# A change to a kernel

A Trainium2 kernel in raw Bass. Each change is traced through the code before it is run; then its result is given, and at the end why.

## The inputs

From the reference program:

~~~python
kernel_name = 'mk_prb_d1_jaxref_r8_12c2d6'
~~~

The reference program's inputs, by name, type and shape:

~~~text
L0_attn_hidden_states: float32 [4, 512, 512]
L0_attn_Wq: float32 [4096, 512]
L0_attn_Wk: float32 [1024, 512]
L0_attn_Wv: float32 [1024, 512]
L0_attn_Wo: float32 [512, 4096]
L0_attn_Wg: float32 [4096, 512]
L0_attn_Win: float32 [32, 512]
L0_attn_dt_bias: float32 [32]
L0_attn_A_log_bias: float32 [32]
L0_attn_gnorm_w: float32 [128]
L0_ffn_router_w: float32 [512, 16]
L0_ffn_router_b: float32 [16]
L0_ffn_router_bias: float32 [16]
L0_ffn_ew1: float32 [16, 512, 128]
L0_ffn_eb1: float32 [16, 128]
L0_ffn_ew2: float32 [16, 512, 128]
L0_ffn_eb2: float32 [16, 128]
L0_ffn_ew3: float32 [16, 128, 512]
L0_ffn_eb3: float32 [16, 512]
L0_ffn_sw1: float32 [512, 256]
L0_ffn_sb1: float32 [256]
L0_ffn_sw2: float32 [512, 256]
L0_ffn_sb2: float32 [256]
L0_ffn_sw3: float32 [256, 512]
L0_ffn_sb3: float32 [512]
~~~

## The kernel

This version passes the check below. Parts that the changes do not touch are left out, as marked.

~~~python
from contextlib import ExitStack
import numpy as np
import concourse.bass as bass
from concourse import mybir
F32 = mybir.dt.float32
F32R = mybir.dt.float32r
I32 = mybir.dt.int32
ALU = mybir.AluOpType
ACT = mybir.ActivationFunctionType
AX = mybir.AxisListType
P = 128
HID = 512
KC = HID // P
H, KV, D = 32, 8, 128
HG = H // KV
# ... lines 16 to 18 left out
ROWS = B // HALVES
NT = ROWS * NCH
NTA = HALVES * NT
TOK = NT * P
E, GROUPS = 16, 4
EG = E // GROUPS
PICKS = 2
MT = NTA * PICKS + E
RMS_EPS = 1e-5
LN_EPS = 1e-5
MASKED = -1e30
LW = H + E
STEPS = KV * ROWS
HALF_PIECES = 6 + 14 * KV + 4
# ... lines 33 to 39 stand in the diff
          gdram, xnd, xts, coefd, rld, bdram, slotmap, part, osd, out):
    ctx = ExitStack()
    with ctx:
        place = {}
        def sb(name, shape, dt=F32):
            t = ctx.enter_context(nc.sbuf_tensor(name, shape, dt))
            place[name] = (nc.sbuf_base - 4 * int(np.prod(shape[1:])), shape)
            return t
        def as_f32(name):
            offset, shape = place[name]
            return nc.alloc_sbuf_tensor_at(name + "_f32", shape, F32, offset=offset)
        def pb(name):
            return ctx.enter_context(nc.psum_tensor(name, [P, 512], F32))
        gate = sb("gate", [P, HG, 512])
        yb = sb("yb", [P, NCH, 512])
        xnh = sb("xnh", [P, KC, TOK], F32R)
        xnl = sb("xnl", [P, KC, TOK], F32R)
        wqh = sb("wqh", [P, KC, 512], F32R)
        wql = sb("wql", [P, KC, 512], F32R)
        experts = nc.alloc_sbuf_tensor_at("experts", [P, E, 1024], F32, offset=place["gate"][0])
        acc = sb("acc", [P, NT, HID])
        coef = sb("coef", [P, 4, NT, H])
        negG = coef[:, 0]
        dt = coef[:, 1]
        wdec = coef[:, 2]
        cdec = coef[:, 3]
# ... lines 66 to 75 stand in the diff
        woh = sb("woh", [P, HG, 512], F32R)
        wol = sb("wol", [P, HG, 512], F32R)
        wkvh = sb("wkvh", [P, KC, 256], F32R)
        wkvl = sb("wkvl", [P, KC, 256], F32R)
        stage = sb("stage", [P, 2, 512])
        qh = sb("qh", [P, HG, 512], F32R)
        ql = sb("ql", [P, HG, 512], F32R)
        kh = sb("kh", [P, 512], F32R)
        kl = sb("kl", [P, 512], F32R)
        knh = sb("knh", [P, 3, P], F32R)
        knl = sb("knl", [P, 3, P], F32R)
        vh = sb("vh", [P, 512], F32R)
        vl = sb("vl", [P, 512], F32R)
        vf = sb("vf", [P, 512])
# ... lines 90 to 127 left out
        khf, klf, vhf, vlf, zhf, qhf, qlf, wghf, wglf = [
            as_f32(name) for name in ("kh", "kl", "vh", "vl", "zh", "qh", "ql", "wgh", "wgl")]
        gflat, rflat, yflat, gmflat = flat(gate), flat(rs), flat(yb), flat(gm)
# ... lines 131 to 147 left out
        def xtile(t):
            if t < NT:
                return acc[:, t, :]
            return gate[:, t - NT, :] if t < NT + 4 else yb[:, t - NT - 4, :]
# ... lines 152 to 159 left out
        m12 = gflat[:, 768:1280].rearrange("p (k t n) -> p k t n", k=PICKS, t=NTA)
# ... lines 161 to 166 left out
        qflat, lflat = flat(qhf), flat(qlf)
# ... lines 168 to 173 left out
        rr, bb, ee_ = [qflat[:, 1344 + i * 32:1376 + i * 32].rearrange("p (k t) -> p k t", k=PICKS)
                       for i in range(3)]
        ri = qflat[:, 1440:1472].bitcast(I32)
        rq = qflat[:, 1472:1504]
        prod = y2[:].rearrange("p (k t n) -> p k t n", k=PICKS, t=NTA)
        cmp_t = lflat[0:1, 0:(MT - E) * (E - 1)].rearrange("p (i e) -> p i e", i=MT - E)
        ef = lflat[0:1, 768:768 + MT - E]
# ... lines 181 to 185 left out
        w12h = [flat(qh)[:, j * 1024:(j + 1) * 1024] for j in range(2)]
        w12l = [flat(ql)[:, j * 1024:(j + 1) * 1024] for j in range(2)]
        w3h = [woh[:, j, :] for j in range(2)]
        w3l = [wol[:, j, :] for j in range(2)]
        xraw = [y2[:], st[:], vf[:], cosb[:]]
        mxh = [wkvh[:, 2 * j:2 * j + 2, :].rearrange("p a b -> p (a b)").rearrange("p (k n) -> p k n", k=KC)
               for j in range(2)]
        mxl = [wkvl[:, 2 * j:2 * j + 2, :].rearrange("p a b -> p (a b)").rearrange("p (k n) -> p k n", k=KC)
               for j in range(2)]
        mth = [gmflat[:, j * P:(j + 1) * P] for j in range(2)]
        mgs = [gmflat[:, 256 + j * P:256 + (j + 1) * P] for j in range(2)]
        mht = [gmflat[:, 512 + j * P:512 + (j + 1) * P] for j in range(2)]
        mhh = [vwh[:, j * P:(j + 1) * P] for j in range(4)]
        mhl = [vwl[:, j * P:(j + 1) * P] for j in range(4)]
# ... lines 200 to 206 stand in the diff
        LG = [SC, YI]
        TZ = [(zh, zl), (wfh, wfl), (vwh, vwl), (sth, stl)]
        TOU = [OU, YE, YI, SC]
        UP = [(PJ[0], PJ[1]), (TR, CS)]
        DN = [[OU, YE, YI, SC], [YI, SC, YI, SC]]
        MX, MU, MH, MO = [PJ[0], PJ[1]], [TR, CS], SC, [OU, YE]
        def sem(name):
            return ctx.enter_context(nc.semaphore(name))
        per_step = dict(
            proj=10, tr=2, score=4, cstate=3, yinter=3, yintra=4, ssq=4, oproj=4,
            vraw=1, ropehi=5, vhi=1, knhi=1, dec=4, expg=3, vwhi=3, whi=4, sthi=3, tanh=4, ysq=4, ssqc=4,
            rsln=1, rms=1, zhi=4,
            coef=1, roperd=5, rope=5, q3lo=1, knlo=1, wsc=4, wlo=4, vwlo=3, stt=3, stlo=3, yt=3, y=4, gated=4, u=4, z=4, accd=4,
            ropelo=4, vlo=1, gmask=4, zlo=4,
        )
        LAGGED = {"oproj", "rsln", "rms", "zhi", "z", "accd", "zlo"}
        S = {k: sem("s_" + k) for k in per_step}
# ... lines 224 to 227 left out
        x_in = [sem(f"x_in{j}") for j in range(XQ)]
# ... lines 229 to 232 left out
        br_out = sem("br_out")
# ... lines 234 to 248 left out
        xts_out = [sem(f"xts_out{j}") for j in range(4)]
# ... lines 250 to 270 left out
        rsoft = sem("rsoft")
        rexp = sem("rexp")
        rk_made = sem("rk_made")
        rk_done = sem("rk_done")
        rk_read = sem("rk_read")
        slots_made = sem("slots_made")
        sc_copied = sem("sc_copied")
        sc_out = sem("sc_out")
        idx_in = sem("idx_in")
        u_up = sem("u_up")
        u_act = sem("u_act")
        u_silu = sem("u_silu")
        u_mul = sem("u_mul")
        u_hi = sem("u_hi")
# ... lines 285 to 291 stand in the diff
        m12_hi = sem("m12_hi")
        m12_lo = sem("m12_lo")
        m3_hi = sem("m3_hi")
        m3_lo = sem("m3_lo")
        mx_tr = sem("mx_tr")
        mx_hi = sem("mx_hi")
        mx_lo = sem("mx_lo")
        m_up = sem("m_up")
        m_tanh = sem("m_tanh")
        m_gs = sem("m_gs")
        m_h = sem("m_h")
        m_ht = sem("m_ht")
        mh_hi = sem("mh_hi")
# ... lines 305 to 313 stand in the diff
        def value(name, s, half, k):
            n = per_step[name]
            if name in LAGGED:
                s = s + half
            return n * (s + 1) + k
        class At:
            def __init__(self, eng, s, half):
                self.eng, self.s, self.half = eng, s, half
            def wait(self, name, k):
                self.put(S[name], value(name, self.s, self.half, k))
            def before(self, name, k):
                self.put(S[name], value(name, self.s, self.half, k - per_step[name]))
            def put(self, semaphore, count):
                if self.eng is nc.sync:
                    hold(self.eng, semaphore, count)
# ... lines 329 to 332 left out
        def hold(eng, semaphore, count):
            eng.wait_ge(semaphore, count)
            eng.sem_inc(passed, 1)
        def end_phase(eng):
            eng.drain().then_inc(phase, 1)
            hold(eng, phase, 4)
# ... lines 339 to 349 left out
        def _(sp):
            for name, n in per_step.items():
                sp.sem_inc(S[name], n)
            sp.sem_inc(wsplit_lo, 2)
            sp.sem_inc(m12_lo, 2)
            sp.sem_inc(m3_lo, 2)
            sp.sem_inc(m_dn, 4)
            def piece(half, n, src):
                hold(sp, wsplit_lo, piece_base(half) + n[0] + 1)
                sp.dma_start(stage[:, n[1], 0:src.shape[-1]], src).then_inc(stg[n[1]], 16)
            xv = x.rearrange("h t p n -> p (h t) n")
            for j in range(XQ):
                if j < 4:
                    sp.dma_start(acc[:, 2 * j:2 * j + 2, :], xv[:, 2 * j:2 * j + 2, :]).then_inc(x_in[j], 16)
                else:
                    sp.dma_start((gate, yb)[j - 4][:], xv[:, 4 * j - 8:4 * j - 4, :]).then_inc(x_in[j], 16)
                if j == 0:
# ... lines 367 to 373 stand in the diff
                if t > NT:
                    hold(sp, xt_lo, t)
                    for k in range(2):
                        hi_lo = (qh, ql)[k]
                        sp.dma_start(xts[k, :, t - 1 - NT, :], plain(hi_lo[:, (t - 1) % 4, :])).then_inc(
                            xts_out[(t - 1) % 4], 16)
                if t < NTA:
                    hold(sp, xt_made, t + 1)
                    sp.dma_start(xnd[t], xring[t % 4]).then_inc(xn_out[t % 4], 16)
            hold(sp, br_lo, 1)
            sp.dma_start(bdram[:, 0, :], plain(brh)).then_inc(br_out, 16)
            sp.dma_start(bdram[:, 1, :], plain(brl)).then_inc(br_out, 16)
            for j in range(4):
                piece(0, (2 + j, j % 2), wq[0, j])
            hold(sp, gt_copied, 1)
            for t in range(NTA):
                sp.dma_start(gdram[t // NT, :, t % NT, :], gT[t % 4 * H:(t % 4 + 1) * H, t // 4, :]).then_inc(g_out, 16)
            hold(sp, rl_made, 1)
            sp.dma_start(rld, rlog.rearrange("p t n -> p (t n)")).then_inc(cf_out, 16)
            hold(sp, cf_made, 1)
            sp.dma_start(coefd, cfall[:, :, NT:NTA, :]).then_inc(cf_out, 16)
            for j in range(4):
                hold(sp, xn_out[j], 16 * 4)
            def attention(half):
                with sp.Fori(0, KV) as kv:
                    kvn = (kv + 1) % KV
                    for b in range(ROWS):
                        s = half * STEPS + kv * ROWS + b
                        at = At(sp, s, half)
                        def gload(c):
# ... lines 404 to 411 left out
                            src = gdram[bass.ds(half, 1), bass.ds(kv * HG, HG), b * NCH + c, :]
# ... lines 413 to 415 left out
                        def att_piece(j, src):
                            piece(half, (6 + kv * 14 + j, j % 2), src)
                        def row(w, k, j):
                            return w[bass.ds(k, 1), j].rearrange("o p n -> (o p) n")
                        if b == 0:
                            att_piece(0, row(wg, kv, 0))
                            att_piece(1, row(wg, kv, 1))
                            hold(sp, g_out, 16 * NTA)
                            hold(sp, phase, 4)
                            gload(0)
                            gload(1)
                            att_piece(2, row(wg, kv, 2))
                            att_piece(3, row(wg, kv, 3))
                            gload(2)
                            att_piece(4, row(wo, kv, 0))
                            att_piece(5, row(wo, kv, 1))
                            gload(3)
                        else:
                            gload(0)
                            gload(1)
                            att_piece(6, row(wo, kv, 2))
                            att_piece(7, row(wo, kv, 3))
# ... lines 438 to 441 left out
                            att_piece(10, row(wq, kv + 1, 0))
                            att_piece(11, row(wq, kv + 1, 1))
                            att_piece(12, row(wq, kv + 1, 2))
                            att_piece(13, row(wq, kv + 1, 3))
# ... lines 446 to 448 left out
            def shared_bias(half):
                hold(sp, br_out, 48)
# ... lines 451 to 457 left out
            hold(sp, cf_out, 32)
            hold(sp, u_up, u_count(0, 0))
            sp.dma_start(rlg.rearrange("p t n -> p (t n)"), rld).then_inc(rt_in, 16)
            sp.dma_start(rtb, rtab.partition_broadcast(P)).then_inc(rt_in, 16)
            for blk in range(2):
                hold(sp, u_up, u_count(0, 2 * blk + 1))
                for j in range(4):
                    hold(sp, xts_out[j], 16 * 4)
                for k in range(2):
                    src = xts[k, :, blk * NCH:(blk + 1) * NCH, :].rearrange("p t (k n) -> p k t n", k=KC)
                    for kc in range(KC):
                        dst = plain((xnh, xnl)[k][:, kc, blk * L:(blk + 1) * L])
                        sp.dma_start(dst.rearrange("p (t n) -> p t n", t=NCH), src[:, kc]).then_inc(xn_in[blk], 16)
                if blk == 0:
                    shared_bias(0)
            for j in range(4):
                piece(1, (2 + j, j % 2), wq[0, j])
            hold(sp, u_add, 8)
            sp.dma_start(part.rearrange("t p n -> p t n"), acc[:]).then_inc(part_out, 16)
            hold(sp, part_out, 16)
            sp.dma_start(acc[:], xv[:, NT:NTA, :]).then_inc(x1_in, 16)
            attention(1)
# ... lines 480 to 486 stand in the diff
                hold(sp, m3_lo, k + 1)
                sp.dma_start(raw3[par], row[:, 1024:1536]).then_inc(m3_in[par], 16)
            def load_bias(bias, k, four):
                hold(sp, m_dn, k + 1)
                sp.dma_start(plain(mb12[four]), bias[:, 0:256]).then_inc(mb_in[four], 16)
                sp.dma_start(plain(mb3[four]), bias[:, 256:768]).then_inc(mb_in[four], 16)
            at.before("u", 4)
            load_up(0)
            load_up(1)
            at.before("expg", 3)
            at.before("gmask", 4)
            for e in range(2):
                load_down(wm[e], e, e)
# ... lines 500 to 505 left out
            hold(sp, u_up, u_count(1, 3))
            for e in range(2, E):
                load_down(wm[e], e, e % 2)
                load_bias(bdram[e], e, e % 4)
                if e + 2 < E:
                    if e + 2 == E - 4:
                        hold(sp, u_down, 2 * NT)
                    load_up(e + 2)
            hold(sp, slots_made, 1)
            with sp.Fori(E // 4, MT // 4) as q:
                for j in range(4):
                    k = q * 4 + j
                    e = sp.value_load(etab[0:1, bass.ds(k, 1)], min_val=0, max_val=E - 1)
                    load_down(wm[bass.ds(e, 1), :, :].rearrange("o p n -> (o p) n"), k, j % 2)
# ... lines 520 to 525 stand in the diff
            for t in range(NT):
                hold(sp, cb, NT + t + 1)
                sp.dma_start(out[1, t], acc[:, t, :]).then_inc(out_done, 16)
            sp.wait_ge(out_done, 16 * NTA)
        @block.gpsimd
        def _(pool):
            g = nc.gpsimd
            made = [0]
            def link(ins):
                made[0] += 1
# ... lines 536 to 545 stand in the diff
                                 pattern=[[-1, P]], channel_multiplier=1))
            link(g.affine_select(out=upper[:], in_=upper[:], compare_op=ALU.is_ge, fill=0.0, base=0,
                                 pattern=[[1, P]], channel_multiplier=-1))
            link(g.affine_select(out=amask[:], in_=amask[:], compare_op=ALU.is_ge, fill=MASKED, base=0,
                                 pattern=[[1, P]], channel_multiplier=-1))
            assert made[0] <= CONSTS
            pool.sem_inc(const_made, CONSTS - made[0])
            def split_lo(half, n, hi_out, lo_out):
                pool.wait_ge(wsplit_hi, piece_base(half) + n[0] + 1)
                g.tensor_tensor(lo_out, stage[:, n[1], 0:lo_out.shape[-1]], hi_out.bitcast(F32), ALU.subtract).then_inc(wsplit_lo, 1)
            for t in range(NTA):
                if t % NT == 0:
                    pool.wait_ge(ln_rstd, t // NT + 1)
                if t >= 4:
                    pool.wait_ge(xn_out[t % 4], 16 * (t // 4))
                    pool.wait_ge(xt_tr, t - 3)
                g.tensor_scalar(xring[t % 4], xtile(t), mv[:, t, 0:1], rstd[:, t:t + 1], ALU.subtract,
                                ALU.mult).then_inc(xt_made, 1)
# ... lines 564 to 570 left out
            pool.wait_ge(br_out, 48)
# ... lines 572 to 577 left out
            def attention(half):
                with pool.Fori(0, KV) as kv:
                    for b in range(ROWS):
                        s = half * STEPS + kv * ROWS + b
                        at = At(pool, s, half)
                        def w_lo(j, hi_out, lo_out):
                            split_lo(half, (6 + kv * 14 + j, j % 2), hi_out, lo_out)
# ... lines 585 to 616 left out
                                weight_lo(2)
                            elif j == 2:
                                gmasked(1)
                        for c in range(NCH - 1):
                            z_lo(pool, at, c + 1)
                            if c < 2:
                                gmasked(c + 2)
                            if b == 1:
                                for j in (2 * c, 2 * c + 1):
                                    if j < 2:
                                        w_lo(8 + j, wkvflat(wkvh, j), wkvflat(wkvl, j))
                                    else:
                                        w_lo(8 + j, wqh[:, j - 2, :], wql[:, j - 2, :])
                            elif half == 1 and c == 2:
# ... lines 631 to 642 stand in the diff
                for i in range(4):
                    o = slice(i * PW, (i + 1) * PW)
                    split_lo(half, (n0 + i, i % 2), wgfh[:, o], wgfl[:, o])
                for c in range(NCH):
                    z_lo(pool, at, c, *TZ[c])
                at.wait("zlo", 4)
            def h_lo(half, f):
                pool.wait_ge(u_hi, u_count(half, f))
                g.tensor_tensor(HL[f], gm[:, f % 2, :], HH[f].bitcast(F32), ALU.subtract).then_inc(u_lo, 1)
            attention(0)
            flush(0)
            h_lo(0, 0)
            g.memset(yb[:], 0.0).then_inc(cleared, 1)
            h_lo(0, 1)
            g.memset(rs[:], 1.0).then_inc(cleared, 1)
            h_lo(0, 2)
            h_lo(0, 3)
            for j in range(4):
                split_lo(1, (2 + j, j % 2), wqh[:, j, :], wql[:, j, :])
            pool.wait_ge(slots_made, 1)
            attention(1)
            flush(1)
            def gather_x(k):
# ... lines 666 to 672 stand in the diff
            for k in range(4):
# ... lines 674 to 695 stand in the diff
            def split_hi(half, n, hi_out):
                act.wait_ge(stg[n[1]], ((piece_base(half) + n[0] - n[1]) // 2 + 1) * 16)
                a.activation(hi_out, stage[:, n[1], 0:hi_out.shape[-1]], ACT.Copy).then_inc(wsplit_hi, 1)
            for dst, src in ((cosb[:], cos), (sinb[:], sin), (dtbb[:], dtb.partition_broadcast(P)),
                             (nA[:], alog.partition_broadcast(P)), (rbb[:], rb.partition_broadcast(P)),
                             (rbiasb[:], rbias.partition_broadcast(P)), (gn[:], gnw), (b1t[:], b1), (b2t[:], b2),
                             (orderb[:], order.partition_broadcast(P))):
                act.dma_start(dst, src).then_inc(const_in, 16)
            act.wait_ge(const_in, 16 * CONST_DMAS)
            act.wait_ge(const_made, CONSTS)
            a.activation(onesr[:], ones[:], ACT.Copy)
            a.activation(gn[:], gn[:], ACT.Copy, scale=0.5).then_inc(aseq, 1)
            a.activation(b1t[:], b1t[:], ACT.Copy, scale=0.5).then_inc(aseq, 1)
            a.activation(nA[:], nA[:], ACT.Exp).then_inc(aseq, 1)
# ... lines 710 to 712 left out
            for r in range(HALVES):
# ... lines 714 to 716 left out
                for t in range(r * NT, (r + 1) * NT):
                    act.wait_ge(xt_tr, t + 1)
                    if t >= NT + 4:
                        act.wait_ge(xts_out[t % 4], 32)
# ... lines 721 to 735 left out
            for j in range(4):
                act.wait_ge(xts_out[j], 64)
# ... lines 738 to 750 left out
            def attention(half):
                with act.Fori(0, KV) as kv:
                    for b in range(ROWS):
                        s = half * STEPS + kv * ROWS + b
                        at = At(act, s, half)
                        def w_hi(j, hi_out):
                            split_hi(half, (6 + kv * 14 + j, j % 2), hi_out)
# ... lines 758 to 785 left out
                        def silu_gate(c):
# ... lines 787 to 789 left out
                            a.activation(gate[:, c, :], PJ[c % 2][:], ACT.Tanh, scale=0.5).then_inc(S["tanh"], 1)
# ... lines 791 to 869 left out
            act.wait_ge(rsoft, 1)
            a.activation(sm, sm, ACT.Exp).then_inc(rexp, 1)
            h_hi(0, 1)
            for f in (2, 3):
                h_act(0, f)
                h_hi(0, f)
            act.wait_ge(u_down, NT)
            for j in range(4):
                split_hi(1, (2 + j, j % 2), wqh[:, j, :])
            act.wait_ge(cleared, 2)
            attention(1)
            flush(1)
            later = {}
            def load_number(k):
# ... lines 884 to 890 stand in the diff
                act.wait_ge(m12_lo, k + 1)
                a.activation(w12h[k % 2], raw, ACT.Copy).then_inc(m12_hi, 1)
            def w3_hi(k):
                act.wait_ge(m3_in[k % 2], 16 * (k // 2 + 1))
                a.activation(w3h[k % 2], raw3[k % 2], ACT.Copy).then_inc(m3_hi, 1)
            def x_hi(k):
                act.wait_ge(mx_tr, k + 1)
                a.activation(mxh[k % 2], MX[k % 2][:].rearrange("p (k n) -> p k n", k=KC), ACT.Copy).then_inc(mx_hi, 1)
# ... lines 899 to 909 stand in the diff
            h_hi(1, 1)
            w12_hi(0)
            h_act(1, 2)
            h_hi(1, 2)
            w12_hi(1)
            h_act(1, 3)
            h_hi(1, 3)
            x_hi(0)
            x_hi(1)
            At(act, 2 * STEPS, 1).wait("oproj", 4)
            w3_hi(0)
            act.wait_ge(u_lo, u_count(1, 3))
            act.wait_ge(slots_made, 1)
            for i in range(MT):
                if E <= i + 3 < MT:
                    load_number(i + 3)
                act.wait_ge(m_up, i + 1)
                if i >= 2:
                    act.wait_ge(m_gs, i - 1)
                a.activation(mth[i % 2], MU[i % 2][:, 0:P], ACT.Tanh, scale=0.5).then_inc(m_tanh, 1)
                if i + 2 < MT:
                    x_hi(i + 2)
                act.wait_ge(m_ht, i + 1)
                a.activation(mhh[i % 4], MH[:, 0:P], ACT.Copy, scale=0.5).then_inc(mh_hi, 1)
                if i + 2 < MT:
                    w12_hi(i + 2)
                if i:
# ... lines 937 to 946 stand in the diff
                nc.tensor.matmul(out_, a_hi, b_hi, start=first, stop=False)
                nc.tensor.matmul(out_, a_hi, b_lo, start=False, stop=False)
                return nc.tensor.matmul(out_, a_lo, b_hi, start=False, stop=last)
            pe.wait_ge(const_made, CONSTS)
            pe.wait_ge(const_in, 16 * CONST_DMAS)
            def turn_rows(t):
                pe.wait_ge(xt_made, t + 1)
                if t >= 2:
                    pe.wait_ge(xt_lo, t - 1)
                for k in range(KC):
                    ins = nc.tensor.transpose(PJ[t % 2][:, k * P:(k + 1) * P], xring[t % 4][:, k * P:(k + 1) * P],
                                              ident[:])
                ins.then_inc(xt_tr, 1)
# ... lines 960 to 992 left out
            def attention(half):
                with pe.Fori(0, KV) as kv:
                    for b in range(ROWS):
                        s = half * STEPS + kv * ROWS + b
# ... lines 997 to 1000 left out
                        def weights(n):
                            pe.wait_ge(wsplit_lo, piece_base(half) + kv * 14 + 6 + n + 2)
# ... lines 1003 to 1173 left out
            def turn_x(k):
                pe.wait_ge(mx_in[k % 4], 16 * (k // 4 + 1))
# ... lines 1176 to 1181 left out
            def expert_up(i):
                pe.wait_ge(mx_lo, i + 1)
                pe.wait_ge(m12_lo, i + 1 + 2)
                pe.wait_ge(mb_in[i % 4], 32 * (i // 4 + 1))
# ... lines 1186 to 1192 left out
                nc.tensor.matmul(bank, onesr[0:2, :], mb12[i % 4], start=False, stop=True).then_inc(m_up, 1)
# ... lines 1194 to 1198 left out
            def expert_down(i):
                pe.wait_ge(mh_lo, i + 1)
                pe.wait_ge(m3_lo, i + 1 + 2)
                if i >= 2:
                    pe.wait_ge(m_ev, i - 1)
# ... lines 1204 to 1218 left out
            for i in range(MT):
                expert_up(i)
                if i + 2 < MT:
# ... lines 1222 to 1225 left out
            expert_down(MT - 1)
        @block.vector
        def _(dve):
            v = nc.vector
            n = [0]
            dve.wait_ge(const_made, CONSTS)
            dve.wait_ge(const_in, 16 * CONST_DMAS)
            def link(ins):
                n[0] += 1
                ins.then_inc(dseq, 1)
                dve.wait_ge(dseq, n[0])
            def bc(ap, shape, axis):
                return ap.unsqueeze(axis).broadcast_to(shape)
            def stats(t):
                dve.wait_ge(x_in[t // 2 if t < NT else t // 4 + 2], 16)
# ... lines 1241 to 1248 left out
            def low_parts(t):
                dve.wait_ge(xt_hi, t + 1)
                if t >= NT + 4:
                    dve.wait_ge(xts_out[t % 4], 32)
# ... lines 1253 to 1277 left out
            link(v.tensor_scalar(dd, zz, -1.0, None, ALU.mult))
# ... lines 1279 to 1293 left out
            link(v.tensor_tensor(ll, ll, ee, ALU.mult))
            link(v.tensor_tensor(ll, ll, dd, ALU.mult))
            link(v.scalar_tensor_tensor(cf[1], zz, 0.0, ll, ALU.max, ALU.add))
            link(v.tensor_scalar(gg, cf[1], -1.0, None, ALU.mult))
            v.tensor_tensor(gg, gg, bc(nA[:], [P, NTA, H], 1), ALU.mult).then_inc(g_made, 1)
# ... lines 1299 to 1302 left out
            v.tensor_scalar(cf[0], gc3, -1.0, None, ALU.mult).then_inc(gcum_made, 1)
# ... lines 1304 to 1308 left out
            link(v.tensor_tensor(cf[2], cf[2], cf[1], ALU.mult))
# ... lines 1310 to 1312 left out
            def late_z(at, c):
                at.wait("rms", 1)
                at.before("u", c + 1)
                v.scalar_tensor_tensor(yb[:, c, :], yb[:, c, :], gn[:, 0:1], rs[:, c, :], ALU.mult,
                                       ALU.mult).then_inc(S["z"], 1)
# ... lines 1318 to 1321 left out
            def attention(half):
                with dve.Fori(0, KV) as kv:
                    for b in range(ROWS):
                        s = half * STEPS + kv * ROWS + b
# ... lines 1326 to 1328 left out
                        def rope(i, bank):
# ... lines 1330 to 1344 left out
                            v.tensor_tensor(t1[:], PJ[bank][:], cosb[:], ALU.mult)
                            v.tensor_tensor(t2[0:hd, slot, :], PJ[bank][hd:D, :], sinb[0:hd, :], ALU.mult)
                            v.tensor_tensor(t2[hd:D, slot, :], PJ[bank][0:hd, :], sinb[hd:D, :],
                                            ALU.mult).then_inc(S["roperd"], 1)
                            at.wait("roperd", i + 1)
                            v.tensor_tensor(t2[:, slot, :], t1[:], t2[:, slot, :], ALU.add).then_inc(S["rope"], 1)
                        def weigh(c):
                            at.wait("score", c + 1)
                            at.wait("dec", c + 1)
                            for h in range(HG):
                                hs = slice(h * P, (h + 1) * P)
                                ins = v.scalar_tensor_tensor(gm[:, c % 2, hs], SC[:, hs], head(1, c, h),
                                                             gm[:, c % 2, hs], ALU.mult, ALU.mult)
                            ins.then_inc(S["wsc"], 1)
                        def vw_lo(c):
                            at.wait("vwhi", c + 1)
                            for h in range(HG):
                                hs = slice(h * P, (h + 1) * P)
                                ins = v.scalar_tensor_tensor(vwl[:, hs], vf[:, c * P:(c + 1) * P], head(2, c, h),
                                                             vwh[:, hs].bitcast(F32), ALU.mult, ALU.subtract)
                            ins.then_inc(S["vwlo"], 1)
                        v.tensor_copy(hcoef[:, b], coef[:, :, b * NCH:(b + 1) * NCH, bass.ds(kv * HG, HG)]).then_inc(
                            S["coef"], 1)
                        at.wait("coef", 1)
                        def gated(c):
                            at.wait("tanh", c + 1)
                            v.scalar_tensor_tensor(gate[:, c, :], gate[:, c, :], 1.0, PJ[c % 2][:], ALU.add,
                                                   ALU.mult).then_inc(S["gated"], 1)
# ... lines 1373 to 1391 left out
                        for c in range(NCH):
# ... lines 1393 to 1403 left out
                            if c < 3:
# ... lines 1405 to 1407 left out
                                else:
                                    at.wait("sthi", c)
                                    at.wait("stt", c)
                                    for h in range(HG):
                                        hs = slice(h * P, (h + 1) * P)
                                        ins = v.scalar_tensor_tensor(st[:, hs], st[:, hs], head(3, c, h),
                                                                     CS[:, hs], ALU.mult, ALU.add)
                                    ins.then_inc(S["stt"], 1)
                            if c:
                                at.wait("yinter", c)
                                at.wait("expg", c)
                                v.tensor_tensor(yb[:, c, :], YE[:], yb[:, c, :], ALU.mult).then_inc(S["yt"], 1)
# ... lines 1420 to 1433 left out
                        for c in range(NCH):
# ... lines 1435 to 1440 left out
                            v.tensor_tensor(yv, yv, gate[:, :, c * P:(c + 1) * P], ALU.mult).then_inc(S["u"], 1)
# ... lines 1442 to 1449 left out
            def h_mul(half, f):
                gv = gm[:, f % 2, :]
                dve.wait_ge(u_act, u_count(half, f))
                v.scalar_tensor_tensor(gv, gv, 1.0, t2[:, f % 2, :], ALU.add, ALU.mult).then_inc(u_silu, 1)
                dve.wait_ge(u_silu, u_count(half, f))
                v.scalar_tensor_tensor(gv, UP[f % 2][1][:], b2t[:, f % 2:f % 2 + 1], gv, ALU.add,
                                       ALU.mult).then_inc(u_mul, 1)
# ... lines 1457 to 1461 left out
            def best_two(first, second, vals, m, rest, work):
                shape = [P, NTA, m]
                left = vals
                for i, pick in enumerate((first, second)):
                    link(v.tensor_reduce(mx1[:, :, 0], left, AX.X, ALU.max))
                    link(v.tensor_tensor(work, left, mx1.broadcast_to(shape), ALU.is_equal))
                    link(v.tensor_tensor(work, work, bc(orderb[:, 0:m], shape, 1), ALU.mult))
                    link(v.tensor_reduce(mx1[:, :, 0], work, AX.X, ALU.max))
                    link(v.tensor_tensor(pick, work, mx1.broadcast_to(shape), ALU.is_equal))
                    if i == 0:
                        link(v.scalar_tensor_tensor(rest, pick, MASKED, vals, ALU.mult, ALU.add))
# ... lines 1473 to 1477 left out
            def route_groups():
# ... lines 1479 to 1481 left out
                link(v.tensor_tensor(sc_, sm, rcp1.broadcast_to([P, NTA, E]), ALU.mult))
# ... lines 1483 to 1487 left out
                link(v.tensor_scalar(keep, keep, -MASKED, MASKED, ALU.mult, ALU.add))
# ... lines 1489 to 1495 left out
            def over_picks(t):
                return t.unsqueeze(1).broadcast_to([P, PICKS, NTA, E])
            def route_slots():
# ... lines 1499 to 1514 left out
                link(v.tensor_tensor(cmp_e, ntl.unsqueeze(1).broadcast_to([P, E, E]),
                                     below.rearrange("p (e k) -> p e k", e=E), ALU.mult))
                summed(base_e, cmp_e)
                link(v.tensor_tensor(end_e, base_e, ntl, ALU.add))
                link(v.tensor_tensor(prod, m12, over_picks(pos), ALU.mult))
# ... lines 1520 to 1522 left out
                for table, result in ((base_e, bb), (numbers, ee_)):
                    for k in range(PICKS):
                        ins = v.tensor_tensor(prod[:, k], m12[:, k], table.unsqueeze(1).broadcast_to([P, NTA, E]),
                                              ALU.mult)
                    link(ins)
                    summed(result, prod)
                link(v.tensor_tensor(prod, m12, over_picks(sc_), ALU.mult))
                summed(gates[:].rearrange("p (t k) -> p k t", k=PICKS), prod)
# ... lines 1531 to 1536 left out
                link(v.scalar_tensor_tensor(bflat, rq, 1.0, bflat, ALU.min, ALU.mult))
                link(v.tensor_tensor(bflat, bflat, eflat, ALU.add))
                link(v.scalar_tensor_tensor(bflat, rflat2, float(MT), bflat, ALU.mult, ALU.add))
                link(v.scalar_tensor_tensor(bflat, rq, float(1 - P * MT), bflat, ALU.mult, ALU.add))
                link(v.tensor_copy(slots[:].rearrange("p (t k) -> p k t", k=PICKS), bb))
                link(v.tensor_tensor(cmp_t, tileno[0:1, 0:MT - E].unsqueeze(2).broadcast_to([1, MT - E, E - 1]),
                                     end_e[0:1, 0:E - 1].unsqueeze(1).broadcast_to([1, MT - E, E - 1]), ALU.is_ge))
                summed(ef, cmp_t)
                v.tensor_copy(etab[:, E:MT], ef).then_inc(slots_made, 1)
# ... lines 1546 to 1576 left out
            def w12_low(k):
                dve.wait_ge(m12_hi, k + 1)
                if k < E:
                    raw = experts[:, k, :]
                else:
                    raw = experts[:, bass.ds(later[k], 1), :].rearrange("p o n -> p (o n)")
                v.tensor_tensor(w12l[k % 2], raw, plain(w12h[k % 2]), ALU.subtract).then_inc(m12_lo, 1)
# ... lines 1584 to 1592 left out
            for i in range(MT):
                if E <= i + 3 < MT:
                    load_number(i + 3)
                dve.wait_ge(m_tanh, i + 1)
                v.scalar_tensor_tensor(mgs[i % 2], mth[i % 2], 1.0, MU[i % 2][:, 0:P], ALU.add, ALU.mult).then_inc(
# ... lines 1598 to 1601 left out
                v.tensor_tensor(mht[i % 2], mgs[i % 2], MU[i % 2][:, P:2 * P], ALU.mult).then_inc(m_h, 1)
                if i + 2 < MT:
                    x_low(i + 2)
                dve.wait_ge(mh_hi, i + 1)
                v.scalar_tensor_tensor(mhl[i % 4], MH[:, 0:P], 0.5, plain(mhh[i % 4]), ALU.mult,
                                       ALU.subtract).then_inc(mh_lo, 1)
                if i + 2 < MT:
                    w12_low(i + 2)
                if i + 1 < MT:
                    w3_low(i + 1)
            def add_picked(t):
                if t < NT:
                    tile = partb[t]
                    dve.wait_ge(part_in, 16 * NT)
# ... lines 1616 to 1627 stand in the diff
_OUT = (HALVES, NT, P, HID)
def kernel(**inputs):
    import concourse.bacc as bacc
    from concourse.bass_utils import run_bass_kernel_spmd
    a = {k: np.asarray(w) for k, w in inputs.items()}
    att = {k[8:]: w for k, w in a.items() if k.startswith("L0_attn_")}
    ffn = {k[7:]: w for k, w in a.items() if k.startswith("L0_ffn_")}
    def by_group(w, n):
        return w.reshape(KV, n, KC, P).transpose(0, 2, 3, 1)
    inv = (np.float32(1.0) / np.float32(10000.0) ** (np.arange(0, D, 2, dtype=np.float32) / np.float32(D)))
    ang = inv.astype(np.float32)[:, None] * np.arange(L, dtype=np.float32)[None, :]
    cos, sin = np.cos(ang).astype(np.float32), np.sin(ang).astype(np.float32)
    def up(ws):
        w = ws.reshape(HID, 2, P).transpose(1, 0, 2)
        return w.reshape(2, KC, P, P).transpose(0, 2, 1, 3).reshape(2, P, HID)
    shared = np.concatenate([up(ffn["sw1"]), up(ffn["sw2"]), ffn["sw3"].reshape(2, P, HID)], axis=2)
    slice0 = np.concatenate([shared[0], np.zeros((P, HID), np.float32)], axis=1).reshape(1, P, KC, 512).transpose(0, 2, 1, 3)
    w12 = np.concatenate([ffn["ew1"], ffn["ew2"]], axis=2).reshape(E, KC, P, 2 * P).transpose(0, 2, 1, 3)
    wm = np.concatenate([w12.reshape(E, P, KC * 2 * P), ffn["ew3"]], axis=2)
    brow = np.concatenate([
        np.concatenate([ffn["eb1"], ffn["eb2"], ffn["eb3"]], axis=1),
        np.concatenate([np.zeros((1, 2 * P), np.float32), ffn["sb3"].reshape(1, HID)], axis=1)])
    rows = np.arange(E)
    rtab = np.concatenate([(rows + 1) * P, (rows[:, None] > rows[None, :]).reshape(-1), np.arange(MT)]).astype(np.float32)
    arrays = dict(
        x=att["hidden_states"].reshape(HALVES, NT, P, HID),
        wq=np.concatenate([by_group(att["Wq"], HG * D), slice0]),
        wg=by_group(att["Wg"], HG * D),
        wkv=np.concatenate([by_group(att["Wk"], D), by_group(att["Wv"], D)], axis=3)
        .reshape(KV, 2, 2, P, 2 * D).transpose(0, 1, 3, 2, 4).reshape(KV, 2, P, 4 * D),
        wo=att["Wo"].reshape(HID, KV, HG, D).transpose(1, 2, 3, 0),
        wlog=np.concatenate([att["Win"].T, ffn["router_w"]], axis=1).reshape(KC, P, LW).transpose(1, 0, 2),
        dtb=att["dt_bias"], alog=att["A_log_bias"], gnw=att["gnorm_w"].reshape(D, 1),
        order=np.arange(E, 0, -1).astype(np.float32),
        rb=ffn["router_b"], rbias=ffn["router_bias"],
        ws1=shared[1], wm=wm, brow=brow,
        b1=ffn["sb1"].reshape(2, P).T, b2=ffn["sb2"].reshape(2, P).T, rtab=rtab,
        cos=np.concatenate([cos, cos]), sin=np.concatenate([-sin, sin]),
    )
    nc = bacc.Bacc("TRN2", target_bir_lowering=False, num_devices=1)
    feed, args = {}, {}
    for name, w in arrays.items():
        w = np.ascontiguousarray(w)
        feed[f"in_{name}"] = w
        args[name] = nc.dram_tensor(f"in_{name}", w.shape, mybir.dt.from_np(w.dtype), kind="ExternalInput").ap()
    def scratch(name, shape, dt=F32):
        return nc.dram_tensor(name, shape, dt, kind="Internal").ap()
    args["gdram"] = scratch("decay_exponents", (HALVES, H, NT, P))
    args["xnd"] = scratch("normalised", (NTA, P, HID))
    args["xts"] = scratch("turned", (2, P, NT, HID))
# ... lines 1678 to 1686 stand in the diff
    return np.asarray(r.results[0]["out"]).reshape(B, L, HID)
~~~

## The check

Each version is built for the chip and then run in the instruction-level simulator with its race detector on. The run must end, and the outputs must be finite and agree with the reference within bounds. A version can fail by a data race, a semaphore race, a deadlock, NaN or inf, wrong values, a read of memory that it has not written, or a refusal by the build. The simulator fills memory that was never written with NaN and refuses most reads of bytes that still belong to an earlier tile.

## Change 1, to the kernel above

~~~diff
--- before.py
+++ after.py
@@ -33,7 +33,7 @@
 SECOND_BASE = 120
 PW = 3 * 512 // 4
 XQ = 6
-CONSTS = 15
+CONSTS = 17
 CONST_DMAS = 10
 RT = E + E * E + MT
 def build(nc, x, order, wq, wg, wkv, wo, wlog, dtb, alog, gnw, rb, rbias, ws1, wm, brow, b1, b2, rtab, cos, sin,
@@ -66,10 +66,10 @@
         hcoef = sb("hcoef", [P, ROWS, 4, NCH, HG])
         slots = sb("slots", [P, NTA * PICKS], I32)
         gates = sb("gates", [P, NTA * PICKS])
-        tokid = sb("tokid", [P, NTA], I32)
+        pairs = sb("pairs", [P, NTA * PICKS, 2], I32)
         sidx = sb("sidx", [P, 2 * PICKS], I32)
-        stok = sb("stok", [P, 2], I32)
-        idxt = sb("idxt", [P, MT], I32)
+        spair = sb("spair", [P, 2 * PICKS, 2], I32)
+        idxt = sb("idxt", [P, MT, 2], I32)
         etab = sb("etab", [1, MT], I32)
         wgh = sb("wgh", [P, KC, 512], F32R)
         wgl = sb("wgl", [P, KC, 512], F32R)
@@ -200,7 +200,7 @@
         mo = [rs[:, j, :] for j in range(4)]
         mb12 = [stl[0:2, 0:256], stl[0:2, 256:512], flat(knh)[0:2, 0:256], flat(knl)[0:2, 0:256]]
         mb3 = [t[0:2, j, :] for t in (woh, wol) for j in (2, 3)]
-        picked = [gate[:, j, :] for j in range(4)] + [qhf[:, j, :] for j in range(4)]
+        picked = [experts[:, t, :] for t in range(NTA)]
         partb = [t[:, j, :] for t in (wghf, wglf) for j in range(4)]
         PJ = [pb("PJ0"), pb("PJ1")]
         SC, TR, YI, YE, CS, OU = [pb(n) for n in ("SC", "TR", "YI", "YE", "CS", "OU")]
@@ -285,7 +285,6 @@
         u_lo = sem("u_lo")
         u_down = sem("u_down")
         u_add = sem("u_add")
-        m12_in = [sem(f"m12_in{j}") for j in range(4)]
         m3_in = [sem("m3_in0"), sem("m3_in1")]
         mb_in = [sem(f"mb_in{j}") for j in range(4)]
         mx_in = [sem(f"mx_in{j}") for j in range(4)]
@@ -305,9 +304,11 @@
         mh_lo = sem("mh_lo")
         m_dn = sem("m_dn")
         m_ev = sem("m_ev")
+        m12_in, m12_from = x_in, 16
         part_in = sem("part_in")
-        mo_out, mo_from = xts_out, 32 * 2
-        pk_in, pk_from = mx_in, 16 * (MT // 4)
+        mo_out = [sem(f"mo_out{j}") for j in range(4)]
+        pk_in = ([(done, 32 * (MT // 4)) for done in mb_in] + [(done, 16 * (MT // 2)) for done in m3_in]
+                 + [(done, m12_from + 16 * (E // 4)) for done in m12_in[0:2]])
         cb_one = sem("cb_one")
         cb = sem("cb")
         out_done = sem("out_done")
@@ -367,7 +368,7 @@
                     hold(sp, const_made, CONSTS)
                     sp.dma_start(wlraw, wlog).then_inc(wl_in, 16)
             sp.dma_start(brraw, brow).then_inc(br_in, 16)
-            sp.dma_start(slotmap.rearrange("(p i) o -> p (i o)", p=P), idxt[:]).then_inc(br_out, 16)
+            sp.dma_start(slotmap.rearrange("(p i) o -> p i o", p=P), idxt[:]).then_inc(br_out, 16)
             for j in range(2):
                 piece(0, (j, j % 2), wkv[0, j])
             for t in range(NTA + 1):
@@ -480,7 +481,7 @@
             shared_pieces(1)
             at = At(sp, 2 * STEPS, 1)
             hold(sp, sc_out, 16 * 4 * KV)
-            sp.dma_start(idxt[:], slotmap.rearrange("(p i) o -> p (i o)", p=P)).then_inc(idx_in, 16)
+            sp.dma_start(idxt[:], slotmap.rearrange("(p i) o -> p i o", p=P)).then_inc(idx_in, 16)
             def load_up(e):
                 sp.dma_start(experts[:, e, :], wm[e, :, 0:1024]).then_inc(m12_in[e % 4], 16)
             def load_down(row, k, par):
@@ -520,6 +521,12 @@
                     load_bias(bdram[bass.ds(e, 1), :, :].rearrange("o r n -> (o r) n"), k, j)
             for t in range(NT):
                 sp.dma_start(partb[t], part[t]).then_inc(part_in, 16)
+            for j in range(4):
+                hold(sp, mo_out[j], 16 * (MT // 4))
+            hold(sp, m12_lo, MT + 2)
+            results = osd[0:NTA * PICKS * P, :].rearrange("(t p k) n -> t p (k n)", p=P, k=PICKS)
+            for t in range(NTA):
+                sp.dma_start(experts[:, t, :], results[t]).then_inc(pk_in[t // 2][0], 16)
             for t in range(NT):
                 hold(sp, cb, t + 1)
                 sp.dma_start(out[0, t], partb[t]).then_inc(out_done, 16)
@@ -536,10 +543,13 @@
                 ins.then_inc(const_made, 1)
                 pool.wait_ge(const_made, made[0])
             link(g.memset(idxt[:], 0))
+            link(g.iota(idxt[:, :, 1], [[1, MT]], base=NTA * PICKS * P, channel_multiplier=MT))
             for t, v in ((ones, 1.0), (ident, 0.0), (upper, 1.0), (amask, 0.0), (lneps, LN_EPS),
                          (rmseps, RMS_EPS), (one, 1.0)):
                 link(g.memset(t[:], v))
-            link(g.iota(tokid[:], [[P, NTA]], base=0, channel_multiplier=1))
+            for k in range(2):
+                link(g.iota(pairs[:, :, k].rearrange("p (t c) -> p t c", c=PICKS), [[(k + 1) * P, NTA], [k, PICKS]],
+                            base=0, channel_multiplier=k + 1))
             for t in (woh, wol):
                 link(g.memset(t[:].bitcast(F32), 0.0))
             link(g.affine_select(out=ident[:], in_=ident[:], compare_op=ALU.not_equal, fill=1.0, base=0,
@@ -631,12 +641,12 @@
                                 hold(pool, sc_out, 16 * 4 * (kv + 1))
                             elif half == 1 and c == 0:
                                 g.tensor_copy(sidx[:], slots[:, bass.ds(kv * 4, 4)]).then_inc(sc_copied, 1)
-                                g.tensor_copy(stok[:], tokid[:, bass.ds(kv * 2, 2)]).then_inc(sc_copied, 1)
+                                g.tensor_copy(spair[:], pairs[:, bass.ds(kv * 4, 4), :]).then_inc(sc_copied, 1)
                                 hold(pool, sc_copied, (kv + 1) * 2)
                                 for k in range(2 * PICKS):
                                     g.indirect_dma_start(
                                         slotmap, bass.IndirectOffsetOnAxis(ap=sidx[:, k:k + 1], axis=0),
-                                        stok[:, k // 2:k // 2 + 1], None).then_inc(sc_out, 16)
+                                        spair[:, k, :], None).then_inc(sc_out, 16)
             def flush(half):
                 at = At(pool, half * STEPS + STEPS, half)
                 n0 = 6 + 14 * KV
@@ -666,7 +676,7 @@
                 if k >= 4:
                     pool.wait_ge(mx_tr, k - 3)
                 g.indirect_dma_start(xraw[k % 4], None, xnd.rearrange("t p n -> (t p) n"),
-                                     bass.IndirectOffsetOnAxis(ap=idxt[:, k:k + 1], axis=0)).then_inc(mx_in[k % 4], 16)
+                                     bass.IndirectOffsetOnAxis(ap=idxt[:, k, 0:1], axis=0)).then_inc(mx_in[k % 4], 16)
             pool.wait_ge(idx_in, 16)
             pool.wait_ge(u_up, u_count(1, 0))
             At(pool, 2 * STEPS, 1).before("u", 4)
@@ -674,22 +684,16 @@
                 gather_x(k)
             for f in range(4):
                 h_lo(1, f)
-            for k in range(4, MT):
-                gather_x(k)
-            def gather_picked(t):
-                if t >= 4:
-                    pool.wait_ge(cb, t - 3)
-                for k in range(PICKS):
-                    r = (PICKS * t + k) % 8
-                    g.indirect_dma_start(picked[r], None, osd.rearrange("p i n -> (p i) n"),
-                                         bass.IndirectOffsetOnAxis(ap=slots[:, PICKS * t + k:PICKS * t + k + 1],
-                                                                   axis=0)).then_inc(pk_in[t % 4], 16)
-            pool.wait_ge(m_up, MT)
-            pool.wait_ge(m12_lo, MT + 2)
-            for j in range(4):
-                pool.wait_ge(mo_out[j], mo_from + 16 * (MT // 4))
-            for t in range(NTA):
-                gather_picked(t)
+            def scatter_rows(i):
+                pool.wait_ge(m_ev, i + 1)
+                g.indirect_dma_start(osd, bass.IndirectOffsetOnAxis(ap=idxt[:, i, 1:2], axis=0), mo[i % 4],
+                                     None).then_inc(mo_out[i % 4], 16)
+            for i in range(MT):
+                if i + 4 < MT:
+                    gather_x(i + 4)
+                if i:
+                    scatter_rows(i - 1)
+            scatter_rows(MT - 1)
         @block.scalar
         def _(act):
             a = nc.scalar
@@ -884,7 +888,7 @@
                 later[k] = act.value_load(etab[0:1, k:k + 1], min_val=0, max_val=E - 1)
             def w12_hi(k):
                 if k < E:
-                    act.wait_ge(m12_in[k % 4], 16 * (k // 4 + 1))
+                    act.wait_ge(m12_in[k % 4], m12_from + 16 * (k // 4 + 1))
                     raw = experts[:, k, :]
                 else:
                     raw = experts[:, bass.ds(later[k], 1), :].rearrange("p o n -> p (o n)")
@@ -899,11 +903,8 @@
             def evict(i):
                 act.wait_ge(m_dn, i + 1 + 4)
                 if i >= 4:
-                    act.wait_ge(mo_out[i % 4], mo_from + 16 * (i // 4))
+                    act.wait_ge(mo_out[i % 4], 16 * (i // 4))
                 a.activation(mo[i % 4], MO[i % 2][:], ACT.Copy).then_inc(m_ev, 1)
-            def store(i):
-                act.wait_ge(m_ev, i + 1)
-                act.dma_start(osd[:, i, :], mo[i % 4]).then_inc(mo_out[i % 4], 16)
             h_act(1, 0)
             h_hi(1, 0)
             h_act(1, 1)
@@ -937,10 +938,7 @@
                     evict(i - 1)
                 if i + 1 < MT:
                     w3_hi(i + 1)
-                if i:
-                    store(i - 1)
             evict(MT - 1)
-            store(MT - 1)
         @block.tensor
         def _(pe):
             def mm3(out_, a_hi, a_lo, b_hi, b_lo, first, last):
@@ -1616,12 +1614,12 @@
                 else:
                     tile = acc[:, t - NT, :]
                     dve.wait_ge(u_add, t + 1)
-                dve.wait_ge(pk_in[t % 4], pk_from + 32 * (t // 4 + 1))
+                done, earlier = pk_in[t // 2]
+                dve.wait_ge(done, earlier + 32)
                 for k in range(PICKS):
-                    r = (PICKS * t + k) % 8
                     if k:
                         dve.wait_ge(cb_one, t + 1)
-                    v.scalar_tensor_tensor(tile, picked[r], gates[:, PICKS * t + k:PICKS * t + k + 1], tile, ALU.mult,
+                    v.scalar_tensor_tensor(tile, picked[t][:, k * HID:(k + 1) * HID], gates[:, PICKS * t + k:PICKS * t + k + 1], tile, ALU.mult,
                                            ALU.add).then_inc((cb_one, cb)[k], 1)
             for t in range(NTA):
                 add_picked(t)
@@ -1678,9 +1676,9 @@
     args["coefd"] = scratch("coefs", (P, 4, NT, H))
     args["rld"] = scratch("router_logits", (P, NTA * E))
     args["bdram"] = scratch("bias_rows", (E + 1, 2, 768))
-    args["slotmap"] = scratch("slot_tokens", (P * MT, 1), I32)
+    args["slotmap"] = scratch("slot_tokens", (P * MT, 2), I32)
     args["part"] = scratch("first_half", (NT, P, HID))
-    args["osd"] = scratch("expert_rows", (P, MT, HID))
+    args["osd"] = scratch("expert_rows", ((NTA * PICKS + MT) * P, HID))
     args["out"] = nc.dram_tensor("out", _OUT, F32, kind="ExternalOutput").ap()
     build(nc, **args)
     r = run_bass_kernel_spmd(nc, [feed], core_ids=[0])
~~~

### Trace

**Step 1, the hunks.**
- CONSTS goes 15 to 17.
- `tokid` becomes `pairs` [P,32,2], `stok` becomes `spair` [P,4,2], and `idxt` becomes [P,48,2].
- `picked` becomes the 16 slots of `experts`.
- The own `m12_in` semaphores go. `m12_in` is now `x_in` with base 16. `mo_out` gets four semaphores of its own. `pk_in` is a list of (semaphore, earlier count).
- The two `slotmap` copies keep both columns.
- SP gains five holds and 16 loads from `osd` into `experts`.
- Pool gains iotas for `idxt` column 1 and for `pairs`.
- The scatter to `slotmap` sends pairs, and `gather_x` uses column 0.
- `gather_picked` and its waits go, and `scatter_rows` comes.
- ACT loses `store`; `evict` and `w12_hi` change bases.
- DVE reads `picked[t]` halves.
- `slotmap` and `osd` change shape.

**Step 2, sizes.** The code uses b of 0 and 1, so ROWS=2. NCH=4, NT=8, NTA=16, MT=16*2+16=48. The three tensors `pairs`, `spair` and `idxt` grow by 192+24+192=408 bytes per partition. The total cannot be formed from the printed lines. Semaphores: four removed, four added.

**Step 3, is `const_made` right?** Linked instructions are now: memset `idxt` 1, iota 2, seven memsets 9, two iotas 11, `woh`/`wol` 13, three affine_selects 16. `assert made[0] <= CONSTS` holds (16<=17), and `sem_inc` adds 1, giving 17. The waits at CONSTS meet exactly that. The `idxt` iota follows its memset through `link`'s wait. SP copies `idxt` to `slotmap` only after `hold(sp, const_made, CONSTS)`.

**Step 4, index values.** `idxt[p,i,1]` = 4096+48p+i, whose last value is 4096+6096+47=10239. `osd` has (32+48)*128=10240 rows, so it is in bounds, and the dummy rows are unique. `pairs[p,2t+c,0]` = 128t+p, the token, because the inner step is 0. `pairs[p,2t+c,1]` = 256t+2p+c. `results` splits rows as "(t p k)", row 256t+2p+k, so column block k of tile t is pick k. First: p=0,t=0,c=1 gives row 1. Middle: t=7,p=5,c=0 gives 1802. Last: t=15,p=127,c=1 gives 3840+254+1=4095, the last row read. `slots` is written through "p (t k) -> p k t", so column 2t+k matches `pairs` and `gates[:, PICKS*t+k]`.

**Step 5, does a slot meet its row?** `slotmap` row p*48+i reads back as `idxt[p,i,:]`. The old gather addressed `osd` as (p i) with the same slot number, so slot s is tile i, partition p. Row p of `mo[i%4]` goes to `idxt[p,i,1]`, that slot's result row. Empty slots keep token 0 and a dummy row. The Trainium skill's DMA page warns that scatter indices must be unique within one DMA; 256t+2p+c and the dummies are all distinct, across DMAs also. Every (token, pick) owns a slot, so rows 0 to 4095 are all written before the read.

**Step 6, `spair` reuse.** For kv, `tensor_copy` of `pairs[:, 4kv:4kv+4, :]` gives 8 values per partition and matches `sidx`. Two increments per kv meet `hold(pool, sc_copied, (kv+1)*2)`. Four scatters add 64, and the c==2 branch holds `16*4*(kv+1)` before the next overwrite. After kv=7, `sc_out` is 512, which SP holds before reloading `idxt`. The initial `slotmap` write is closed by `pool.wait_ge(br_out, 48)`. Values stay under 2^24, so a copy through fp32 is exact.

**Step 7, `x_in` reused.** `x_in[0..3]` reach 16 at the start, and `stats` waits for 16. SP issues `load_up(0)` after `at.before("u", 4)` in half 1, long after DVE passed those waits. Loads e=0,4,8,12 raise `x_in[0]` to 32,48,64,80; `w12_hi(k)` waits 16+16*(k//4+1): 32 for k=0, 80 for k=12. Could loads e and e+4 overlap? `load_up(4)` follows `load_down(2)`, which holds `m3_lo` 3, hence `w3_hi(0)`, which ACT runs after `w12_hi(0)`. They are ordered.

**Step 8, `mo` ring.** `evict(0..3)` wait at most 0. `evict(4)` waits `mo_out[0]`>=16, which only scatter 0 gives. `evict(47)` waits 16*11=176 on `mo_out[3]`. Scatter i waits `m_ev` i+1, attached to the activation itself, so the data is complete. One scatter per semaphore is in flight. Removing `store` also removes ACT's self-wait, but no printed ACT instruction reads `mo`.

**Step 9, can Pool's order deadlock?** Pool trip i runs `gather_x(i+4)`, needing `mx_tr` i+1, then `scatter_rows(i-1)`, needing `m_ev` i. Trip 0: gather 4 needs turn 0. Trip 1: gather 5 needs turn 1, and scatter 0 needs evict 0, hence `expert_down(0)`. That takes up(1) and the nearby turns of x_2 or x_3, whose gathers came before the loop. Trip 20: gather 24 needs turn 20; scatter 19 needs evict 19, which needs scatter 15 from trip 16 and the down of tile 19, which needs x no later than about 22, already gathered. Trip 47: no gather, scatter 46; then scatter 47. The PE turn lines are left out in part; the printed `i + 2 < MT` bound supports that lead. No cycle appears.

**Step 10, final holds.** SP holds each `mo_out[j]` at 16*12=192, reached by 12 scatters. `m12_lo` reaches 2+48=50=MT+2. `w12_low(47)` is thus done, and it waited for `m12_hi` 48, so both readers of `experts` are finished. Nothing before these holds needs `cb`, so there is no loop with DVE.

**Step 11, `pk_in` counts.** The list has 4+2+2=8 entries, indexed t//2 from 0 to 7. `mb_in[j]` has 32*12=384, `m3_in` has 16*24=384, `x_in[0..1]` have 80. Each gets two more loads, +32. DVE waits 416, 416 or 112, so partial counts of two DMAs in flight cannot satisfy it: the skill's DMA page says only the full count means the data landed, and here the full sum of both is required. Were the old increments finished? `mo_out` complete implies evict 47, down 47, up 47 and its `mb_in` waits, and `w3_hi(47)`; `x_in` finished at tile 15.

**Step 12, memory of `experts`.** 16*4 KiB = 64 KiB covers `gate`, `yb`, `xnh`, `xnl`, `wqh`, `wql` (8+8+16+16+8+8). `partb` lies in `wgh`/`wgl`, outside it. The expert loads already filled all 16 slots before. `w12h` lies in `qh`, no longer overwritten, so the removed `m_up` wait has nothing to guard. The slice [P,512] of `picked[t]` fits the accumulate shape.

**Step 13, races between scatters.** Scatters i and i+1 may be in flight together into `osd`, at disjoint rows; reads follow all four holds.

**Step 14, weighing.** No fault was found. The riskiest new access is SP's load of `results[t]` over `experts`, closed by `hold(sp, mo_out[j], 16 * (MT // 4))` and `hold(sp, m12_lo, MT + 2)`. Residual risk lies in unseen SBUF space, the zero-step iota and how the detector sees the reused semaphores. The forecast is a pass.

Verdict before the run: it passes the check (chance of passing: 84 in 100).

### Result

The version passed the check. It also gave the right result on a Trainium2 chip.

## Why change 1 passed

A near version failed with a data race:

~~~text
RaceCondition: Single-core race (core 0)
WRITE(expert_rows) without proper synchronization with prior op WRITE(expert_rows) that updates mo_out0 to 16, but this WRITE only waited on mo_out0 >= 0. Both are SDMA packets (numbered per (queue, engine) ring, over the whole run, in the order their producers registered them): prior is packet #38 on SWDGE queue 0 (qPoolDynamic) engine 0; current is packet #40 on SWDGE queue 0 (qPoolDynamic) engine 0: same ring (engine 0), but no packet from #38 up to (not including) #40 carries DMB or WB, and a bit on the later packet itself orders nothing before it. Remedy: DMB or WB on the earlier packet ( [cut]
[cut]
~~~

From that version to this one:

~~~diff
--- before.py
+++ after.py
@@ -308,5 +308,6 @@
         part_in = sem("part_in")
         mo_out = [sem(f"mo_out{j}") for j in range(4)]
-        pk_in = [(done, 16 * (MT // 4)) for done in mx_in] + [(done, 32 * (MT // 4)) for done in mb_in]
+        pk_in = ([(done, 32 * (MT // 4)) for done in mb_in] + [(done, 16 * (MT // 2)) for done in m3_in]
+                 + [(done, m12_from + 16 * (E // 4)) for done in m12_in[0:2]])
         cb_one = sem("cb_one")
         cb = sem("cb")
@@ -543,5 +544,5 @@
                 pool.wait_ge(const_made, made[0])
             link(g.memset(idxt[:], 0))
-            link(g.iota(idxt[:, :, 1], [[0, MT]], base=NTA * PICKS * P, channel_multiplier=1))
+            link(g.iota(idxt[:, :, 1], [[1, MT]], base=NTA * PICKS * P, channel_multiplier=MT))
             for t, v in ((ones, 1.0), (ident, 0.0), (upper, 1.0), (amask, 0.0), (lneps, LN_EPS),
                          (rmseps, RMS_EPS), (one, 1.0)):
@@ -1678,5 +1679,5 @@
     args["slotmap"] = scratch("slot_tokens", (P * MT, 2), I32)
     args["part"] = scratch("first_half", (NT, P, HID))
-    args["osd"] = scratch("expert_rows", ((NTA * PICKS + 1) * P, HID))
+    args["osd"] = scratch("expert_rows", ((NTA * PICKS + MT) * P, HID))
     args["out"] = nc.dram_tensor("out", _OUT, F32, kind="ExternalOutput").ap()
     build(nc, **args)
~~~

The weak place is the scatter into `osd`. `scatter_rows(i)` waits only for `m_ev` at `i + 1`, and `evict` waits only for the scatter four tiles earlier, so neighbouring scatters can be in flight together. The DMA page says that DMAs are not ordered even on the same engine and queue; only a completion semaphore orders them. Safety therefore needs disjoint rows.

Used slots carry 256t+2p+c, distinct from 0 to 4095. Empty slots keep their initial value, and `link(g.iota(idxt[:, :, 1], [[1, MT]], base=NTA * PICKS * P, channel_multiplier=MT))` makes it 4096+48p+i, distinct up to 10239. `osd` has (32+48)*128 = 10240 rows.

The near version used `[[0, MT]]` with `channel_multiplier=1`: row 4096+p for every tile, in an `osd` of 33*128 = 4224 rows. Two tiles with an empty slot on the same partition wrote the same row. The message reports this: two writes of `expert_rows`, the prior one bringing `mo_out0` to 16 (scatter 0), the later having waited only for 0. The later is likely scatter 1, 2 or 3; the message does not name it. Those rows are never read, since `results` takes only `osd[0:NTA * PICKS * P, :]`, so likely no value would change on a chip (not run).

The trace in hindsight. Steps 4 and 13 decided it: the dummy rows are distinct across tiles, and scatters in flight together touch disjoint rows. Step 4 names the property that the near version lacked, and step 5 repeats it across DMAs. Recounted: 408 bytes of growth in the three tensors' own sizes, 16 linked constants plus 1, last row 10239, waits of 416, 416 and 112, and 192 for each `mo_out`. Step 2 left the SBUF total open because lines are missing, and step 9 rested partly on left-out PE lines for where the turns stand. The pass settles both, along with the doubts about the zero-step iota and the reused semaphores; the correct chip run covers this version's values.

To carry over. When several indirect scatters may be in flight into one DRAM tensor, check that the destination rows are distinct across the DMAs as well as within each one, padding rows included, even if nobody reads those rows.
